# A change to a kernel

A Trainium2 kernel in raw Bass. Each change is traced through the code before it is run; then its result is given, and at the end why.

## The inputs

From the reference program:

~~~python
kernel_name = 'mk_flamingo_gated_d2_seqx_r4_1506d0'
~~~

The reference program's inputs, by name, type and shape:

~~~text
x: float32 [8, 256, 1024]
ctx_4096: float32 [8, 256, 1024]
g_xattn: float32 [2]
g_ffn: float32 [2]
L0_ffn_gate_w: float32 [16, 1024]
L0_ffn_u: float32 [1792, 1024]
L0_ffn_g: float32 [1792, 1024]
L0_ffn_d: float32 [1024, 1792]
L1_xattn_Wq: float32 [1024, 1024]
L1_xattn_bq: float32 [1024]
L1_xattn_Wk: float32 [1024, 1024]
L1_xattn_bk: float32 [1024]
L1_ffn_w_gate: float32 [512, 1024]
L1_ffn_s_wgate: float32 [512]
L1_ffn_w_up: float32 [512, 1024]
L1_ffn_s_wup: float32 [512]
L1_ffn_w_down: float32 [1024, 512]
L1_ffn_s_wdown: float32 [1024]
L1_ffn_inv_gate: float32 [1024]
L1_ffn_inv_up: float32 [1024]
L1_ffn_inv_inter: float32 [512]
~~~

## The kernel

This version passes the check below. Parts that the changes do not touch are left out, as marked.

~~~python
from contextlib import ExitStack, contextmanager
import numpy as np
import concourse.bass as bass
from concourse import mybir
from concourse.alu_op_type import AluOpType as ALU
F32 = mybir.dt.float32
F32R = mybir.dt.float32r
BF16 = mybir.dt.bfloat16
I32 = mybir.dt.int32
U32 = mybir.dt.uint32
ACT = mybir.ActivationFunctionType
AX_X = mybir.AxisListType.X
P = 128
B, L, D = 8, 256, 1024
# ... lines 15 to 22 left out
    held = []
    def take(name):
        held.append(nc.alloc_semaphore(name=name))
# ... lines 26 to 36 left out
def at_least(eng, sem, n):
    if not isinstance(n, int) or n > 0:
        eng.wait_ge(sem, n)
# ... lines 40 to 78 left out
def lag_attention(nc, x, ctx, gate, tables, Wq, Wq_home, X, scales_after, produced):
    C = 512
    with ExitStack() as ctx_:
        def sb(name, shape, dt=F32):
            return ctx_.enter_context(nc.sbuf_tensor("la_" + name, shape, dt))
        held = ctx_.enter_context(phase_semaphores(nc, reuse=True))
        def sem(name):
            return held("la_" + name)
        bank = [ctx_.enter_context(nc.psum_tensor(f"la_bank{i}", [P, 512], F32)) for i in range(8)]
# ... lines 88 to 107 left out
        tg = sb("tg", [P, 1])
# ... lines 109 to 112 left out
        ident = sb("ident", [P, P])
# ... lines 114 to 131 left out
        norm = BatchScale(nc, ctx_, "first_ln")
# ... lines 133 to 192 left out
        def _(pool):
# ... lines 194 to 217 left out
            def c_sums(u):
                at_least(pool, s["prods"], 4 * u + 2)
                at_least(pool, s["corr_pe"], 2 * u)
                pool.tensor_tensor(cs[:, 0, :], prod[:, 0, :], prod[:, 1, :], ALU.add).then_inc(s["sums"], 1)
                at_least(pool, s["prods"], 4 * u + 4)
                pool.tensor_tensor(cs[:, 1, :], prod[:, 2, :], prod[:, 3, :], ALU.subtract).then_inc(s["sums"], 1)
            def o_sum(u, i):
# ... lines 225 to 227 left out
                pool.tensor_tensor(osum[:, i, :], oprod[:, a, :], oprod[:, a + 1, :],
                                   ALU.add if i % 2 == 0 else ALU.subtract).then_inc(s["osums"], 1)
# ... lines 230 to 254 left out
        def _(act):
            act.wait_ge(s["gate_in"], 16)
            act.activation(tg[:], graw[:], ACT.Tanh).then_inc(s["tgd"], 1)
            act.wait_ge(s["consts"], 2)
            def normalise(u, b, h, j):
                at_least(act, s["spec_q"], u)
                tile = 2 * b + j
                xs = X[:, bass.ds(tile, 1), halfsl(h)]
                act.wait_ge(norm.ready, b + 1)
                scale, bias = norm.scale[:, bass.ds(tile, 1)], norm.shift[:, bass.ds(tile, 1)]
                act.activation(q_n[:, j, :], xs, ACT.Identity, scale=scale, bias=bias).then_inc(s["q_ready"], 1)
# ... lines 266 to 288 left out
            def exponent(u, c):
                at_least(act, s["maxed"], 4 * u + c + 1)
                at_least(act, s["wtr"], u)
                act.activation(wt[:, c, :], corr[:, c, :], ACT.Exp, bias=neg_max[:, c:c + 1]).then_inc(s["exed"], 1)
            def share(u, c):
                act.wait_ge(s["wrec"], 4 * u + c + 1)
                act.activation(wt[:, c, :], wt[:, c, :], ACT.Identity, scale=wrec[:, c:c + 1]).then_inc(s["wdone"], 1)
# ... lines 296 to 326 left out
        def _(dve):
# ... lines 328 to 335 left out
            def c_products(u, h):
# ... lines 337 to 339 left out
                for i, (qk, vk) in enumerate(((0, 0), (1, 2), (1, 1), (0, 2))):
                    dve.tensor_tensor(prod[:, i, :], bank[qk][:], v_spectrum(u, vk), ALU.mult).then_inc(s["prods"], 1)
            def top_lags(u, earlier, between):
                def finish(c, part):
# ... lines 344 to 350 left out
                    else:
                        dve.reciprocal(wrec[:, c:c + 1], wsum[:, c:c + 1]).then_inc(s["wrec"], 1)
                for c in range(4):
# ... lines 354 to 361 left out
                    dve.tensor_scalar(neg_max[:, c:c + 1], top[:, c, 0:1], -1.0, None, ALU.mult).then_inc(s["maxed"], 1)
# ... lines 363 to 382 left out
            def o_products(u, h):
# ... lines 384 to 386 left out
                for i, two in enumerate(pairs):
                    at_least(dve, s["osums"], 4 * u + (i - 1 if i >= 2 else 0))
                    for k, (vk, bk) in enumerate(two):
                        dve.tensor_tensor(oprod[:, 2 * (i % 2) + k, :], bank[bk][:], v_spectrum(u, vk),
                                          ALU.mult).then_inc(s["oprods"], 1)
            def add(u, b, h, j):
                at_least(dve, s["out_pe"], 2 * u + j + 1)
                xs = X[:, bass.ds(2 * b + j, 1), halfsl(h)]
                dve.scalar_tensor_tensor(out=xs, in0=bank[4 + j][:].rearrange("p (a c) -> p a c", a=1), scalar=tg[:, 0:1], in1=xs,
                                         op0=ALU.mult, op1=ALU.add).then_inc(s[f"added{j}"], 1)
# ... lines 397 to 429 left out
        def _(pe):
            pe.wait_ge(s["tab_in"], 16)
            pe.wait_ge(s["consts"], 1)
# ... lines 433 to 511 left out
class BatchScale:
    LINKS = 2
    STEPS = 8
    def __init__(self, nc, ctx, tag):
        def sb(name, shape):
            return ctx.enter_context(nc.sbuf_tensor(f"{tag}_{name}", shape, F32))
# ... lines 518 to 522 left out
        self.scale, self.shift = (sb(n, [P, TILES]) for n in ("scale", "shift"))
    def signal_with(self, sem):
        self.chain, self.var_ready, self.set, self.links, self.taken, self.ready = (
            sem(f"{self.tag}_{n}") for n in ("chain", "var_ready", "set", "links", "taken", "ready"))
    def prepare(self, pool):
        for column, value in ((self.power, -0.5), (self.eps, EPS), (self.less, -1.0), (self.half, -0.5), (self.more, 1.5), (self.one, 1.0)):
            pool.memset(column, value).then_inc(self.set, 1)
        pool.memset(self.other, 0.0).then_inc(self.taken, 1)
    def on_pool(self, pool, b, n=None):
        n = b if n is None else n
        if isinstance(n, int) and n == 0:
            pool.wait_ge(self.set, 6)
        pool.wait_ge(self.var_ready, n + 1)
        mean, variance = self.mv[:, :, 0], self.mv[:, :, 1]
        def link(i, out, one, two, op):
            pool.tensor_tensor(out, one, two, op).then_inc(self.links, 1)
            pool.wait_ge(self.links, self.STEPS * n + i)
        link(1, self.var, variance, self.eps, ALU.add)
        link(2, self.root, self.var, self.power, ALU.pow)
        link(3, self.step, self.root, self.root, ALU.mult)
        link(4, self.step, self.step, self.var, ALU.mult)
        link(5, self.step, self.step, self.half, ALU.mult)
        link(6, self.step, self.step, self.more, ALU.add)
        link(7, self.now, self.root, self.step, ALU.mult)
        link(8, self.var, mean, self.less, ALU.mult)
        pool.tensor_tensor(self.other, self.half, self.half, ALU.mult).then_inc(self.taken, 1)
        pool.tensor_tensor(self.scale[:, bass.ds(2 * b, 2)], self.now, self.one, ALU.mult)
        pool.tensor_tensor(self.shift[:, bass.ds(2 * b, 2)], self.var, self.now, ALU.mult).then_inc(self.ready, 1)
        pool.wait_ge(self.ready, n + 1)
    def variance(self, dve, X, b, n=None):
        n = b if n is None else n
        dve.memset(self.spare, 0.0)
        for j in range(2):
            for g in range(2):
                x = X[:, bass.ds(2 * b + j, 1), g * 512:(g + 1) * 512].rearrange("p o d -> p (o d)")
                last = dve.bn_stats(self.stats[:, j, g, :], x)
        last.then_inc(self.chain, 1)
        dve.wait_ge(self.chain, n + 1)
        dve.wait_ge(self.taken, n + 1)
        dve.memset(self.spare, 0.0)
        for j in range(2):
            last = dve.bn_aggr(self.mv[:, j, :], self.stats[:, j, :, :].rearrange("p a b -> p (a b)"))
        last.then_inc(self.var_ready, 1)
# ... lines 566 to 575 left out
def route(nc, gate_wT, X, norm, normal, listed, slots, weights, first_tile, Wk, W, M32, bk, bq,
          shift, key_bias, constant):
    with ExitStack() as ctx:
        def sb(name, shape, dt=F32):
            return ctx.enter_context(nc.sbuf_tensor("rt_" + name, shape, dt))
        held = ctx.enter_context(phase_semaphores(nc))
        def sem(name):
            return held("rt_" + name)
        RING = 4
        bank = [ctx.enter_context(nc.psum_tensor(f"rt_bank{i}", [P, 512], F32)) for i in range(8)]
# ... lines 586 to 589 left out
        ident = sb("ident", [P, P])
        before = sb("before", [P, P])
# ... lines 592 to 619 left out
        stored = [sem(f"stored{i}") for i in range(RING)]
        norm.signal_with(sem)
        block = ctx.enter_context(nc.Block())
        @block.sync
        def _(sp):
# ... lines 625 to 630 left out
            for t in range(TILES):
                sp.wait_ge(s["xn_ready"], t + 1)
                sp.dma_start(normal[t * P:(t + 1) * P, :], xn[:, t % RING, :]).then_inc(stored[t % RING], 16)
                if t % 2 == 1 and t // 2 + 1 < KD:
                    load_part(t // 2 + 1)
            for i in range(RING):
                sp.wait_ge(stored[i], 16 * (TILES // RING))
        @block.gpsimd
        def _(pool):
            pool.memset(ones[:], 1.0).then_inc(s["one"], 1)
            pool.wait_ge(s["one"], 1)
            pool.affine_select(out=ident[:], in_=ones[:], compare_op=ALU.is_equal, fill=0.0, base=0,
                               pattern=[[-1, P]], channel_multiplier=1).then_inc(s["consts"], 1)
            pool.affine_select(out=before[:], in_=ones[:], compare_op=ALU.is_gt, fill=0.0, base=0,
                               pattern=[[1, P]], channel_multiplier=-1).then_inc(s["consts"], 1)
            pool.iota(expert_i[:], pattern=[[1, EXPERTS]], base=0, channel_multiplier=0,
                      allow_small_or_imprecise_dtypes=True).then_inc(s["consts"], 1)
            pool.iota(token[:], pattern=[[P, TILES]], base=0, channel_multiplier=1,
                      allow_small_or_imprecise_dtypes=True).then_inc(s["consts"], 1)
            pool.iota(count_i[:], pattern=[[1, P]], base=0, channel_multiplier=0,
                      allow_small_or_imprecise_dtypes=True).then_inc(s["consts"], 1)
# ... lines 652 to 654 left out
        def _(act):
            def normalise(t):
                if t >= RING:
                    act.wait_ge(s["turned"], t - RING + 1)
                    act.wait_ge(stored[t % RING], 16 * (t // RING))
                if t == TILES - 2:
                    act.wait_ge(norm.ready, 1)
                act.activation(xn[:, t % RING, :], X[:, t, :], ACT.Identity, scale=norm.scale[:, t:t + 1],
                               bias=norm.shift[:, t:t + 1]).then_inc(s["xn_ready"], 1)
# ... lines 664 to 682 left out
        def _(dve):
# ... lines 684 to 686 left out
            dve.tensor_tensor(bb[:], b_raw[:, 0, :], b_raw[:, 1, :], ALU.mult).then_inc(s["dot"], 1)
            dve.wait_ge(s["dot"], 1)
            dve.tensor_reduce(b_sum[:], bb[:], AX_X, ALU.add).then_inc(s["dot"], 1)
# ... lines 690 to 705 left out
            def link(ins):
                nonlocal n
                n += 1
                ins.then_inc(s["chain"], 1)
                dve.wait_ge(s["chain"], n)
# ... lines 711 to 720 left out
            dve.wait_ge(s["consts"], 3)
# ... lines 722 to 726 left out
            dve.tensor_tensor(both[:], is_k[0][:], is_k[1][:], ALU.add).then_inc(s["chain"], 1)
# ... lines 728 to 746 left out
            link(dve.scalar_tensor_tensor(out=rank[:], in0=tiles_at[:, 0:EXPERTS].unsqueeze(1).broadcast_to([P, TILES, EXPERTS]),
                                          scalar=float(P), in1=rank[:], op0=ALU.mult, op1=ALU.add))
            for k in range(2):
                link(dve.tensor_tensor(is_k[k][:], is_k[k][:], rank[:], ALU.mult))
                link(dve.tensor_reduce(slot_f[:, :, k], is_k[k][:], AX_X, ALU.add))
# ... lines 752 to 756 left out
            dve.wait_ge(s["consts"], 5)
# ... lines 758 to 761 left out
            dve.tensor_tensor(by_token, by_token, token[:].unsqueeze(2).broadcast_to([P, TILES, 2 * ROW_TILES]), ALU.mult).then_inc(s["hot"], 1)
            for i in range(RING):
                dve.wait_ge(stored[i], 16 * (TILES // RING))
# ... lines 765 to 780 left out
        def _(pe):
            pe.wait_ge(s["consts"], 3)
            pe.wait_ge(s["gw_in"], 16)
            def turn(t, k):
                return pe.transpose(bank[2 * (t % 2) + k // 4][:, (k % 4) * P:(k % 4 + 1) * P],
                                    xn[:, t % RING, k * P:(k + 1) * P], ident[:])
            def sums():
                pe.wait_ge(s["chain"], 6)
# ... lines 789 to 833 left out
def experts(nc, gate_up, down, normal, listed, produced, first_tile, W, M32, M, features_T, fT, fT_parts):
    with ExitStack() as ctx:
        held = ctx.enter_context(phase_semaphores(nc))
        def sb(name, shape, dt=F32):
            return ctx.enter_context(nc.sbuf_tensor("ex_" + name, shape, dt))
        def sem(name):
            return held("ex_" + name)
        bank = [ctx.enter_context(nc.psum_tensor(f"ex_bank{i}", [P, 512], F32)) for i in range(8)]
# ... lines 842 to 844 left out
        dn = sb("dn", [INTER, SLOTS, D])
        small = sb("small", [P, 4], I32)
        current, nought, spare = small[:, 0:2], small[:, 2:3], small[:, 3:4]
        xr = sb("xr", [P, 2, D])
# ... lines 849 to 851 left out
        y, xs = W[1][:, 0, :], W[1][:, 1, :]
        ident = sb("ident", [P, P])
        names = """one consts current rows_ready rows_held turned xT_act xT_dve gate_done up_half up_done silu_done hT_ready down_done
# ... lines 855 to 867 left out
        def _(sp):
# ... lines 869 to 877 left out
            for e in range(EXPERTS):
                lo, hi = bounds(sp, e)
                with sp.Fori(lo, hi) as g:
                    row = sp.snap(g * P)
                    sp.wait_ge(s["y_dve"], g + 2)
                    sp.dma_start(produced[bass.ds(row, P), :], y[:]).then_inc(s["y_st"], 16)
# ... lines 884 to 887 left out
        def _(pool):
            pool.memset(ident[:], 1.0).then_inc(s["one"], 1)
            pool.wait_ge(s["one"], 1)
            pool.affine_select(out=ident[:], in_=ident[:], compare_op=ALU.is_equal, fill=0.0, base=0,
                               pattern=[[-1, P]], channel_multiplier=1).then_inc(s["consts"], 1)
            made = [0]
            def gather(g, half):
                made[0] += 2
                if isinstance(g, int):
# ... lines 897 to 899 left out
                pool.tensor_tensor(current[:, half:half + 1], listed[:, bass.ds(g, 1)], nought[:], ALU.add).then_inc(s["current"], 1)
                pool.wait_ge(s["current"], reached)
                pool.tensor_tensor(spare[:], nought[:], nought[:], ALU.add).then_inc(s["current"], 1)
                pool.indirect_dma_start(out=xr[:, half, :], out_offset=None, in_=normal,
                                        in_offset=bass.IndirectOffsetOnAxis(ap=current[:, half:half + 1], axis=0)).then_inc(arrived[half], 16)
# ... lines 905 to 923 left out
        def _(act):
# ... lines 925 to 934 left out
            def tile(g):
# ... lines 936 to 938 left out
                if isinstance(g, int) and g < KD:
                    part = merged_columns(g)
                    act.activation(M[0][part], M32[part], ACT.Copy).then_inc(s["m_hi"], 1)
                elif isinstance(g, int):
# ... lines 943 to 954 left out
            act.activation(sg[:, 0:1], ident[0:INTER, 0:1], ACT.Copy).then_inc(s["all_stored"], 1)
        @block.vector
        def _(dve):
# ... lines 958 to 962 left out
            def hold(g):
                dve.wait_ge(s["rows_ready"], g + 1)
                at_least(dve, s["turned"], 2 * g)
                dve.tensor_copy(xs, xr[:, bass.ds(g % 2, 1), :].rearrange("p o d -> p (o d)")).then_inc(s["rows_held"], 1)
# ... lines 967 to 971 left out
            def tile(g):
                dve.wait_ge(s["silu_done"], g + 1)
                dve.wait_ge(s["up_done"], g + 1)
                dve.tensor_tensor(hT[:], sg[:], bank[1][0:INTER, 0:P], ALU.mult).then_inc(s["hT_ready"], 1)
                rows_out(g + 1)
                hold(g + 2)
                if isinstance(g, int) and g < KD:
# ... lines 979 to 981 left out
                elif isinstance(g, int):
# ... lines 983 to 993 left out
        def _(pe):
            pe.wait_ge(s["consts"], 1)
            def turn(g):
                pe.wait_ge(s["rows_held"], g + 1)
                for k in range(KD):
                    m = pe.transpose(bank[2 + k // 4][:, (k % 4) * P:(k % 4 + 1) * P], xs[:, k * P:(k + 1) * P], ident[:])
# ... lines 1000 to 1028 left out
SCORE_SCALE = float(D) ** -0.5
def context_attention(nc, produced, slots, weights, ffn_gate, features, features_T, M, shift, key_bias, constant, gate, X,
                      after, ffn, xn, xT, fT, fT_parts):
    with ExitStack() as ctx:
        def sb(name, shape, dt=F32):
            return ctx.enter_context(nc.sbuf_tensor("xa_" + name, shape, dt))
        def pair(name, shape):
            return [sb(name + "_hi", shape, F32R), sb(name + "_lo", shape, F32R)]
        held = ctx.enter_context(phase_semaphores(nc, reuse=True))
        def sem(name):
            return held("xa_" + name)
        bank = [ctx.enter_context(nc.psum_tensor(f"xa_bank{i}", [P, 512], F32)) for i in range(8)]
        norm = BatchScale(nc, ctx, "ln")
        norm.signal_with(sem)
        after.signal_with(sem)
        got = ffn.rows
        gates = sb("gates", [P, 3])
        tg_ffn, tg, half_constant = gates[:, 0:1], gates[:, 1:2], gates[0:2, 2:3]
# ... lines 1047 to 1051 left out
        f = sb("f", [P, 2, D])
        pT = sb("pT", [P, 2, L])
        prob = xn[:, 0, 0:2 * L].rearrange("p (j l) -> p j l", j=2)
        ident = sb("ident", [P, P])
# ... lines 1056 to 1058 left out
        row_max, bias, row_sum, row_gain = (small[:, i, :] for i in range(4))
        names = """gate_in consts one tg_done xn_ready turned xT_act xT_dve g_pe g_out s_pe maxed exped p_turned pT_out
                   out_pe added nought at combined row_gate row_pe row_hi row_lo ones fT_in fT_hi fT_lo f_in chain gains""".split()
# ... lines 1062 to 1071 left out
        def _(sp):
            sp.dma_start(tg, column(gate, 1)).then_inc(s["gate_in"], 16)
            sp.dma_start(tg_ffn, column(ffn_gate, 0)).then_inc(s["gate_in"], 16)
# ... lines 1075 to 1082 left out
            for b in range(1, B):
                if b + 1 < B:
                    load_turned(b + 1)
                load_rows(b)
            sp.wait_ge(s["combined"], 4 * B)
            for i in range(2):
                sp.dma_start(got[i][:], ffn.smooth_rows[i]).then_inc(ffn.rows_in[i], 16)
        @block.gpsimd
        def _(pool):
            pool.memset(nought, 0).then_inc(s["nought"], 1)
            pool.wait_ge(s["nought"], 1)
            def gather(b, i):
# ... lines 1095 to 1098 left out
                pool.tensor_tensor(place, slots[:].rearrange("p t k -> p (t k)")[:, bass.ds(n, 1)], nought, ALU.add).then_inc(s["at"], 1)
                pool.wait_ge(s["at"], 2 * n + 1)
                pool.tensor_tensor(spare, nought, nought, ALU.add).then_inc(s["at"], 1)
                pool.indirect_dma_start(out=landing(b, i), out_offset=None, in_=produced,
                                        in_offset=bass.IndirectOffsetOnAxis(ap=place, axis=0)).then_inc(
# ... lines 1104 to 1106 left out
            pool.memset(ident[:], 1.0).then_inc(s["one"], 1)
            pool.wait_ge(s["one"], 1)
            pool.affine_select(out=ident[:], in_=ident[:], compare_op=ALU.is_equal, fill=0.0, base=0,
                               pattern=[[-1, P]], channel_multiplier=1).then_inc(s["consts"], 1)
            norm.prepare(pool)
            after.prepare(pool)
            gather(1, 0)
            gather(1, 1)
            norm.on_pool(pool, 0)
            gather(1, 2)
            gather(1, 3)
            for b in range(B):
                if b == 1:
                    for i in range(2):
                        pool.dma_start(ffn.held[i][:].rearrange("p (k n) -> p k n", k=KD),
                                       ffn.weights[i].rearrange("(k p) n -> p k n", p=P)).then_inc(ffn.weights_in, 16)
                if b + 1 < B:
                    norm.on_pool(pool, b + 1)
                for i in range(4):
                    if b + 2 < B:
                        gather(b + 2, i)
                if b + 1 < B:
                    after.on_pool(pool, b)
        @block.scalar
        def _(act):
# ... lines 1132 to 1135 left out
            def row_high(b):
                act.wait_ge(s["row_pe"], b + 1)
                at_least(act, s["s_pe"], b)
                act.activation(row[0][:], row_bank, ACT.Identity, bias=half_constant).then_inc(s["row_hi"], 1)
            def g_out(b, m):
                act.wait_ge(s["g_pe"], KD * b + m + 1)
                at_least(act, s["s_pe"], b)
                act.activation(G[:, m, :], bank[2 + m % 2][:, 0:L], ACT.Identity, bias=shift[:, m:m + 1]).then_inc(s["g_out"], 1)
            def normalise(b):
                act.wait_ge(norm.ready, b + 1)
# ... lines 1146 to 1148 left out
                for j in range(2):
                    tile = 2 * b + j
                    act.activation(xn[:, j, :], X[:, tile, :], ACT.Identity, scale=norm.scale[:, tile:tile + 1],
                                   bias=norm.shift[:, tile:tile + 1]).then_inc(s["xn_ready"], 1)
# ... lines 1153 to 1158 left out
            act.wait_ge(s["gate_in"], 32)
            act.activation(tg_ffn, tg_ffn, ACT.Tanh).then_inc(s["tg_done"], 1)
            act.activation(tg, tg, ACT.Tanh).then_inc(s["tg_done"], 1)
            act.wait_ge(s["consts"], 1)
            act.wait_ge(s["row_gate"], 2)
            act.activation(ones[:], ident[0:2, :], ACT.Identity, scale=0.0, bias=1.0).then_inc(s["ones"], 1)
# ... lines 1165 to 1171 left out
            for b in range(B):
                for j in range(2):
                    act.wait_ge(s["maxed"], 2 * b + j + 1)
                    act.activation(prob[:, j, :], bank[4 + j][:, 0:L], ACT.Exp, scale=SCORE_SCALE,
                                   bias=bias[:, j:j + 1]).then_inc(s["exped"], 1)
                if b + 1 < B:
# ... lines 1178 to 1183 left out
                if b + 1 < B:
# ... lines 1185 to 1189 left out
                if b + 2 < B:
                    features_high(b + 2)
        @block.vector
        def _(dve):
            dve.wait_ge(s["tg_done"], 2)
            dve.tensor_scalar(row_gate, row_gate, tg_ffn, None, ALU.mult).then_inc(s["row_gate"], 1)
            dve.tensor_scalar(half_constant, constant[0:2, :], 0.5, None, ALU.mult).then_inc(s["row_gate"], 1)
            dve.wait_ge(s["row_gate"], 2)
            def combine(b, i):
# ... lines 1199 to 1204 left out
                x = X[:, bass.ds(2 * b + i // 2, 1), :].rearrange("p o d -> p (o d)")
                dve.scalar_tensor_tensor(out=x, in0=landing(b, i), scalar=row_gate[:, bass.ds(n, 1)], in1=x,
                                         op0=ALU.mult, op1=ALU.add).then_inc(s["combined"], 1)
# ... lines 1208 to 1212 left out
            def row_low(b):
                dve.wait_ge(s["row_hi"], b + 1)
                at_least(dve, s["s_pe"], b)
                dve.scalar_tensor_tensor(out=row[1][:], in0=row_bank, scalar=half_constant,
                                         in1=row[0][:].bitcast(F32), op0=ALU.add, op1=ALU.subtract).then_inc(s["row_lo"], 1)
# ... lines 1218 to 1227 left out
            norm.variance(dve, X, 0)
# ... lines 1229 to 1234 left out
            for b in range(B):
                dve.wait_ge(s["s_pe"], b + 1)
                for j in range(2):
                    last = dve.tensor_reduce(row_max[:, j:j + 1], bank[4 + j][:, 0:L], AX_X, ALU.max)
                last.then_inc(s["chain"], 1)
                dve.wait_ge(s["chain"], b + 1)
                dve.tensor_scalar(bias, row_max, -SCORE_SCALE, None, ALU.mult).then_inc(s["maxed"], 2)
                if b + 1 < B:
                    row_low(b + 1)
                dve.wait_ge(s["exped"], 2 * b + 2)
                dve.tensor_reduce(row_sum, prob, AX_X, ALU.add).then_inc(s["gains"], 1)
                dve.wait_ge(s["gains"], 3 * b + 1)
                dve.reciprocal(row_sum, row_sum).then_inc(s["gains"], 1)
                dve.wait_ge(s["gains"], 3 * b + 2)
                dve.tensor_scalar(row_gain, row_sum, tg, None, ALU.mult).then_inc(s["gains"], 1)
                if b + 1 < B:
                    dve.wait_ge(s["combined"], 4 * (b + 2))
                    norm.variance(dve, X, b + 1)
                if b + 2 < B:
                    for i in range(4):
                        combine(b + 2, i)
                if b + 1 < B:
                    rows_out(b + 1)
                dve.wait_ge(s["gains"], 3 * b + 3)
                for i in range(4):
                    j, h = i // 2, i % 2
                    dve.wait_ge(s["out_pe"], 4 * b + i + 1)
                    x = X[:, 2 * b + j, h * 512:(h + 1) * 512]
                    dve.scalar_tensor_tensor(out=x, in0=bank[out_bank[i]][:], scalar=row_gain[:, j:j + 1], in1=x,
                                             op0=ALU.mult, op1=ALU.add).then_inc(s["added"], 1)
                if b + 2 < B:
                    features_low(b + 2)
                if b + 1 < B:
                    dve.wait_ge(s["added"], 4 * b + 4)
                    after.variance(dve, X, b)
        @block.tensor
        def _(pe):
            def turn(b):
                pe.wait_ge(s["row_lo"], b + 1)
                pe.wait_ge(s["consts"], 1)
                for j in range(2):
                    pe.wait_ge(s["xn_ready"], 2 * b + j + 1)
                    for k in range(KD):
                        mm = pe.transpose(bank[turned_bank[2 * j + k // 4]][:, (k % 4) * P:(k % 4 + 1) * P],
                                          xn[:, j, k * P:(k + 1) * P], ident[:])
                    mm.then_inc(s["turned"], 1)
            def row_term(b):
                at_least(pe, s["fT_lo"], 4 * b)
                for k in range(KD):
                    for part in range(2):
                        mm = pe.matmul(row_bank, key_bias[:, k, 2 * part:2 * part + 2], fT_parts[part][:, k, :],
                                       start=(k == 0 and part == 0), stop=(k == KD - 1 and part == 1))
                mm.then_inc(s["row_pe"], 1)
            def g_block(b, m):
                at_least(pe, s["g_out"], KD * b + m - 1)
                if m < 2:
                    at_least(pe, s["added"], 4 * (b - 1))
                at_least(pe, s["fT_lo"], 4 * b)
                for k in range(KD):
                    mm = split_product(pe, bank[2 + m % 2][:, 0:L], [M[part][:, k, m * P:(m + 1) * P] for part in range(2)],
                                       [fT_parts[part][:, k, :] for part in range(2)], k == 0, k == KD - 1)
                mm.then_inc(s["g_pe"], 1)
            def scores(b):
# ... lines 1298 to 1303 left out
                for j in range(2):
                    at_least(pe, s["added"], 4 * (b - 1) + j + 1)
                    for m in range(KD):
                        pe.matmul(bank[4 + j][:, 0:L], xT[:, m, j * P:(j + 1) * P], G[:, m, :], start=(m == 0), stop=False)
                    for part in range(2):
                        mm = pe.matmul(bank[4 + j][:, 0:L], ones[:], row[part][:], start=False, stop=(part == 1))
                mm.then_inc(s["s_pe"], 1)
            def turn_shares(b):
                pe.wait_ge(s["exped"], 2 * b + 2)
                for j in range(2):
                    for i in range(2):
                        mm = pe.transpose(bank[4][:, i * L + j * P:i * L + (j + 1) * P], prob[:, j, i * P:(i + 1) * P], ident[:])
                mm.then_inc(s["p_turned"], 1)
            def outputs(b):
                pe.wait_ge(s["pT_out"], b + 1)
                pe.wait_ge(s["f_in"], 16 * (b + 1))
                for i in range(4):
                    j, h = i // 2, i % 2
                    if i == 2 and b + 1 < B:
                        pe.wait_ge(s["g_out"], KD * (b + 2))
                    for k in range(2):
                        mm = pe.matmul(bank[out_bank[i]][:], pT[:, k, j * P:(j + 1) * P], f[:, k, h * 512:(h + 1) * 512], start=(k == 0), stop=(k == 1))
                    mm.then_inc(s["out_pe"], 1)
# ... lines 1327 to 1331 left out
            for b in range(B):
                if b + 1 < B:
# ... lines 1334 to 1337 left out
                if b + 1 < B:
                    for m in range(2, KD):
                        g_block(b + 1, m)
                    turn(b + 1)
                outputs(b)
                if b + 1 < B:
                    scores(b + 1)
HIDDEN = 512
QMAX = 127.0
SWIGLU_LIMIT = 10.0
def row(vector):
    return vector.rearrange("(a b) -> a b", a=1).partition_broadcast(P).rearrange("p a b -> p (a b)")
class Loaded:
    def __init__(self, nc, ctx, weights, smooth_rows):
        self.weights, self.smooth_rows = weights, smooth_rows
        def sb(name, shape, dt):
            return ctx.enter_context(nc.sbuf_tensor("ffn_" + name, shape, dt, side="right"))
        self.held = [sb(f"w{i}", [P, KD * HIDDEN], BF16) for i in range(2)]
        self.rows = [sb(f"row{i}", [P, D], F32) for i in range(2)]
        self.weights_in = ctx.enter_context(nc.semaphore("ffn_weights_in"))
        self.rows_in = [ctx.enter_context(nc.semaphore(f"ffn_rows_in{i}")) for i in range(2)]
def quantised_ffn(nc, ffn, w_down_T, s_gate, s_up, s_down, inv_inter, gate, X, norm, out):
    KH = HIDDEN // P
    with ExitStack() as ctx:
        def sb(name, shape, dt=F32):
            return ctx.enter_context(nc.sbuf_tensor("qf_" + name, shape, dt))
        held = ctx.enter_context(phase_semaphores(nc))
        def sem(name):
            return held("qf_" + name)
        bank = [ctx.enter_context(nc.psum_tensor(f"qf_bank{i}", [P, 512], F32)) for i in range(8)]
        w_g, w_u = ffn.held
        w_d = sb("w_d", [P, KD * HIDDEN], BF16)
        smooth = ffn.rows
        smooth_h = sb("smooth_h", [P, HIDDEN])
        scale_w = [sb("scale_wg", [P, HIDDEN]), sb("scale_wu", [P, HIDDEN])]
        scale_d = sb("scale_wd", [P, D])
        tg = sb("tg", [P, 1])
# ... lines 1375 to 1396 stand in the diff
        vec_in = [sem(f"vec_in{i}") for i in range(6)]
        norm.signal_with(sem)
        block = ctx.enter_context(nc.Block())
        def pipeline(eng, step):
            def one(t):
                step(lambda off: t + off if not isinstance(t, int) or 0 <= t + off < TILES else None)
            for t in range(-3, 3):
                one(t)
            with eng.Fori(3, TILES - 3) as t:
# ... lines 1406 to 1411 stand in the diff
        def _(sp):
            sp.dma_start(tg[:], column(gate, 1)).then_inc(s["gate_in"], 16)
            def load_row(i, t, v):
                sp.dma_start(t[:], row(v)).then_inc(vec_in[i], 16)
            load_row(2, scale_w[0], s_gate)
            load_row(3, scale_w[1], s_up)
            load_row(4, smooth_h, inv_inter)
            load_row(5, scale_d, s_down)
# ... lines 1420 to 1426 stand in the diff
            pool.memset(minus_magic[:], -MAGIC).then_inc(s["consts"], 1)
            pool.memset(plus_magic[:], MAGIC).then_inc(s["consts"], 1)
            pool.memset(ident[:], 1.0).then_inc(s["one"], 1)
# ... lines 1430 to 1452 stand in the diff
                    pool.wait_ge(s["hidden_b"], m + 1)
                    at_least(pool, s["magic_h"], m)
                    pool.tensor_tensor(hs[:], hidden_b[:], smooth_h[:], ALU.mult).then_inc(s["hs"], 1)
# ... lines 1456 to 1471 stand in the diff
                    act.activation(hq[:], hs[:], ACT.Identity, scale=inv_h[:, 0:1], bias=plus_magic[:, 0:1]).then_inc(s["magic_h"], 1)
                if m is not None:
                    act.wait_ge(s["gated"], m + 1)
                    act.activation(bank[4][:], gated[:], ACT.Silu).then_inc(s["silu"], 1)
                if d is not None:
                    act.wait_ge(s["turned_h"], d + 1)
                    at_least(act, s["down_pe"], 2 * d)
                    act.activation(q_h[:].rearrange("p k t -> p (k t)"), bank[6][:], ACT.Identity, bias=minus_magic[:, 0:1]).then_inc(s["qh_ready"], 1)
                if f is not None:
                    for i in range(4):
                        act.wait_ge(s["turned_g"] if i < 2 else s["turned_u"], f + 1)
                        at_least(act, s["gate_pe"] if i < 2 else s["up_pe"], f)
# ... lines 1484 to 1501 stand in the diff
                if isinstance(e, int) and e == 0:
                    dve.wait_ge(vec_in[5], 16)
                    dve.wait_ge(s["tg_done"], 1)
                    dve.tensor_scalar(scale_d[:], scale_d[:], tg[:, 0:1], None, ALU.mult).then_inc(s["scale_d_ready"], 1)
                    dve.wait_ge(s["scale_d_ready"], 1)
# ... lines 1507 to 1514 stand in the diff
                    dve.scalar_tensor_tensor(out=gated[:], in0=bank[4][:], scalar=scale_x[:, bass.ds(m, 1), 0],
                                             in1=scale_w[0][:], op0=ALU.mult, op1=ALU.mult).then_inc(s["gated"], 1)
                if m is not None:
                    dve.wait_ge(s["up_pe"], m + 1)
                    dve.scalar_tensor_tensor(out=up[:], in0=bank[5][:], scalar=scale_x[:, bass.ds(m, 1), 1],
# ... lines 1520 to 1539 stand in the diff
                    dve.wait_ge(s["hchain"], 2 * m + 1)
                    dve.tensor_scalar(scale_h[:, bass.ds(m, 1)], peak_h[:], 1.0 / QMAX, 1e-8, ALU.mult, ALU.max).then_inc(s["hchain"], 1)
                    dve.wait_ge(s["hchain"], 2 * m + 2)
                    dve.memset(spare[:], 0.0)
                    dve.reciprocal(inv_h[:], scale_h[:, bass.ds(m, 1)]).then_inc(s["scale_h"], 1)
            pipeline(dve, step)
        @block.tensor
        def _(pe):
            pe.wait_ge(s["consts"], 3)
            def step(on):
                f, m, d = on(1), on(0), on(-1)
                if isinstance(m, int) and m == 0:
                    pe.wait_ge(ffn.weights_in, 32)
                if isinstance(d, int) and d == 0:
                    pe.wait_ge(s["w_d_in"], 16)
# ... lines 1555 to 1561 stand in the diff
                if d is not None:
                    pe.wait_ge(s["magic_h"], d + 1)
                    at_least(pe, s["y_ready"], 2 * d)
                    for k in range(KH):
                        mm = pe.transpose(bank[6][:, k * P:(k + 1) * P], hq[:, k * P:(k + 1) * P], ident[:])
                    mm.then_inc(s["turned_h"], 1)
                if f is not None:
                    for i, name in enumerate("gu"):
# ... lines 1570 to 1576 stand in the diff
                    for i in range(2):
                        for k in range(KH):
                            mm = pe.matmul(bank[7 - i][:], q_h[:, k, :], w_d[:, k * D + i * 512:k * D + (i + 1) * 512],
                                           start=(k == 0), stop=(k == KH - 1))
                        mm.then_inc(s["down_pe"], 1)
            pipeline(pe, step)
OUTPUT = (B, L, D)
def build(nc, x, ctx, ctx_T, g_xattn, g_ffn, router_T, gate_up, down, Wq, bq, Wk, bk, w_gate_T, w_up_T, w_down_T,
          s_gate, s_up, s_down, inv_gate, inv_up, inv_inter, tables, out):
    normal = nc.dram_tensor("normal", (TILES * P, D), F32, kind="Internal").ap()
    produced = nc.dram_tensor("produced", (MAX_TILES * P, D), F32, kind="Internal").ap()
    with ExitStack() as stack:
        def sb(name, shape, dt=F32):
            return stack.enter_context(nc.sbuf_tensor(name, shape, dt))
        shift = sb("shift", [P, KD])
        key_bias = sb("key_bias", [P, KD, 4], F32R)
        constant = sb("constant", [P, 1])
        X = sb("X", [P, TILES, D])
        running = BatchScale(nc, stack, "running_ln")
        with ExitStack() as projection:
            def with_guest(name, guest):
                at = -(-nc.sbuf_base // 32) * 32
                owner = projection.enter_context(nc.sbuf_tensor(name, [P, KD, D], F32R))
                return owner, nc.alloc_sbuf_tensor_at(guest, [P, KD, D], F32, offset=at)
            M_hi, Wq_home = with_guest("M_hi", "Wq")
            lag_attention(nc, x, ctx, g_xattn, tables, Wq, Wq_home, X, running, produced)
            M_lo, M32 = with_guest("M_lo", "M32")
            slots = projection.enter_context(nc.sbuf_tensor("slots", [P, TILES, 2], U32))
            weights = projection.enter_context(nc.sbuf_tensor("weights", [P, TILES, 2], F32))
            first_tile = projection.enter_context(nc.sbuf_tensor("first_tile", [P, EXPERTS + 1], I32))
            with ExitStack() as lists:
                listed = lists.enter_context(nc.sbuf_tensor("listed", [P, ROW_TILES], I32))
                at = -(-nc.sbuf_base // 32) * 32
                W = [Wq_home, lists.enter_context(nc.sbuf_tensor("Wk", [P, KD, D], F32))]
                def quarter(name, i, dt=F32):
                    return nc.alloc_sbuf_tensor_at(name, [P, KD, L], dt, offset=at + i * 2 * D * 4)
                xn = W[1][:, 0:2, :]
                fT, fT_parts, xT = quarter("fT", 1), [quarter("fT_high", 2, F32R), quarter("fT_low", 1, F32R)], quarter("xT", 3)
                route(nc, router_T, X, running, normal, listed, slots, weights, first_tile, Wk, W, M32, bk, bq,
                      shift, key_bias, constant)
                experts(nc, gate_up, down, normal, listed, produced, first_tile, W, M32, [M_hi, M_lo], ctx_T, fT, fT_parts)
                ffn = Loaded(nc, stack, (w_gate_T, w_up_T), (row(inv_gate), row(inv_up)))
                context_attention(nc, produced, slots, weights, g_ffn, ctx, ctx_T, [M_hi, M_lo], shift, key_bias, constant, g_xattn, X, running, ffn,
                                  xn, xT, fT, fT_parts)
        quantised_ffn(nc, ffn, w_down_T, s_gate, s_up, s_down, inv_inter, g_ffn, X, running, out)
def kernel(**inputs):
# ... lines 1623 to 1630 left out
    laid_out = {
# ... lines 1632 to 1634 left out
        "down": a["L0_ffn_d"].reshape(D, EXPERTS, INTER).transpose(1, 2, 0),
        "Wq": a["L1_xattn_Wq"], "bq": columns(a["L1_xattn_bq"]), "Wk": a["L1_xattn_Wk"], "bk": columns(a["L1_xattn_bk"]),
        "w_gate_T": a["L1_ffn_w_gate"].T, "w_up_T": a["L1_ffn_w_up"].T, "w_down_T": a["L1_ffn_w_down"].T,
# ... lines 1638 to 1649 left out
~~~

## The check

Each version is built for the chip and then run in the instruction-level simulator with its race detector on. The run must end, and the outputs must be finite and agree with the reference within bounds. A version can fail by a data race, a semaphore race, a deadlock, NaN or inf, wrong values, a read of memory that it has not written, or a refusal by the build. The simulator fills memory that was never written with NaN and refuses most reads of bytes that still belong to an earlier tile.

## Change 1, to the kernel above

~~~diff
--- before.py
+++ after.py
@@ -1375,22 +1375,23 @@
         ident = sb("ident", [P, P])
         minus_magic = sb("minus_magic", [P, 1])
         plus_magic = sb("plus_magic", [P, 1])
-        xf = sb("xf", [P, D], BF16)
-        xs = [sb("xs_g", [P, D]), sb("xs_u", [P, D])]
-        xq = [sb("xq_g", [P, D]), sb("xq_u", [P, D])]
+        xf = sb("xf", [P, 2, D], BF16)
+        xs = [sb("xs_g", [P, 2, D]), sb("xs_u", [P, 2, D])]
+        xq = [sb("xq_g", [P, 2, D]), sb("xq_u", [P, 2, D])]
         q = [sb("q_g", [P, KD, P], BF16), sb("q_u", [P, KD, P], BF16)]
-        peak, inv_x = (sb(n, [P, 2]) for n in ("peak", "inv_x"))
+        peak = sb("peak", [P, 2])
+        inv_x = sb("inv_x", [P, 2, 2])
         scale_x = sb("scale_x", [P, TILES, 2])
         gated, up = (sb(n, [P, HIDDEN]) for n in ("gated", "up"))
-        hidden_b = sb("hidden_b", [P, HIDDEN], BF16)
+        product, hidden_b = (sb(n, [P, HIDDEN], BF16) for n in ("product", "hidden_b"))
         hs = sb("hs", [P, HIDDEN])
         hq = sb("hq", [P, HIDDEN])
         peak_h, inv_h = (sb(n, [P, 1]) for n in ("peak_h", "inv_h"))
         spare = sb("spare", [P, 1])
         scale_h = sb("scale_h", [P, TILES])
         q_h = sb("q_h", [P, KH, P], BF16)
-        y = sb("y", [P, D])
-        final = sb("final", [P, D])
+        y = sb("y", [P, 2, D])
+        final = sb("final", [P, 2, D])
         names = """gate_in w_d_in scale_d_ready one consts tg_done xf_ready xg_ready xu_ready chain scale_ready magic_x turned_g turned_u q_ready gate_pe up_pe gated silu up hidden hidden_b hs hchain scale_h magic_h
                    turned_h qh_ready down_pe y_ready added stored""".split()
         s = {n: sem(n) for n in names}
@@ -1406,6 +1407,8 @@
                 one(t)
             for t in range(TILES - 3, TILES + 2):
                 one(t)
+        def turn_of(buffer, t):
+            return tile_of(buffer, t % 2)
         def tile_of(tensor, t):
             return tensor[:, bass.ds(t, 1), :].rearrange("p o d -> p (o d)")
         @block.sync
@@ -1420,7 +1423,7 @@
             ov = out.rearrange("b (j p) d -> (b j) p d", p=P)
             with sp.Fori(0, TILES) as t:
                 sp.wait_ge(s["added"], t + 1)
-                sp.dma_start(ov[bass.ds(t, 1)].rearrange("o p d -> p (o d)"), final[:]).then_inc(s["stored"], 16)
+                sp.dma_start(ov[bass.ds(t, 1)].rearrange("o p d -> p (o d)"), turn_of(final, t)).then_inc(s["stored"], 16)
             sp.wait_ge(s["stored"], 16 * TILES)
         @block.gpsimd
         def _(pool):
@@ -1430,23 +1433,25 @@
             pool.wait_ge(s["one"], 1)
             pool.affine_select(out=ident[:], in_=ident[:], compare_op=ALU.is_equal, fill=0.0, base=0,
                                pattern=[[-1, P]], channel_multiplier=1).then_inc(s["consts"], 1)
-            pool.dma_start(w_d[:].rearrange("p (k n) -> p k n", k=KH), w_down_T.rearrange("(k p) n -> p k n", p=P)).then_inc(s["w_d_in"], 16)
-            norm.prepare(pool)
             for i in range(2):
                 pool.wait_ge(ffn.rows_in[i], 16)
             def step(on):
                 a, m, e = on(2), on(0), on(-2)
-                if isinstance(a, int) and a == 2:
-                    norm.on_pool(pool, B - 1, 0)
                 if a is not None:
                     for i, ready in enumerate(("xg_ready", "xu_ready")):
+                        if isinstance(a, int) and a == 0 and i == 1:
+                            continue
                         pool.wait_ge(s["xf_ready"], a + 1)
-                        at_least(pool, s["magic_x"], 2 * (a - 1) + i + 1 if not (isinstance(a, int) and a == 0) else 0)
-                        pool.tensor_tensor(xs[i][:], xf[:], smooth[i][:], ALU.mult).then_inc(s[ready], 1)
+                        at_least(pool, s["magic_x"], 2 * (a - 2) + i + 1)
+                        pool.tensor_tensor(turn_of(xs[i], a), turn_of(xf, a), smooth[i][:], ALU.mult).then_inc(s[ready], 1)
+                if isinstance(a, int) and a == 1:
+                    pool.dma_start(w_d[:].rearrange("p (k n) -> p k n", k=KH), w_down_T.rearrange("(k p) n -> p k n", p=P)).then_inc(s["w_d_in"], 16)
+                    norm.prepare(pool)
+                    norm.on_pool(pool, B - 1, 0)
                 if e is not None:
                     pool.wait_ge(s["y_ready"], 2 * e + 2)
-                    at_least(pool, s["stored"], 16 * e)
-                    pool.tensor_tensor(final[:], y[:], tile_of(X, e), ALU.add).then_inc(s["added"], 1)
+                    at_least(pool, s["stored"], 16 * (e - 1))
+                    pool.tensor_tensor(turn_of(final, e), turn_of(y, e), tile_of(X, e), ALU.add).then_inc(s["added"], 1)
                 if m is not None:
                     if isinstance(m, int) and m == 0:
                         pool.wait_ge(vec_in[4], 16)
@@ -1456,16 +1461,14 @@
             pipeline(pool, step)
         @block.scalar
         def _(act):
-            act.wait_ge(s["gate_in"], 16)
-            act.activation(tg[:], tg[:], ACT.Tanh).then_inc(s["tg_done"], 1)
-            act.wait_ge(s["consts"], 3)
             def step(on):
                 a, f, m, d = on(3), on(1), on(0), on(-1)
                 if f is not None:
                     for i in range(2):
                         act.wait_ge(s["scale_ready"], f + 1)
-                        at_least(act, s[("turned_g", "turned_u")[i]], f)
-                        act.activation(xq[i][:], xs[i][:], ACT.Identity, scale=inv_x[:, i:i + 1], bias=plus_magic[:, 0:1]).then_inc(s["magic_x"], 1)
+                        at_least(act, s[("turned_g", "turned_u")[i]], f - 1)
+                        act.activation(turn_of(xq[i], f), turn_of(xs[i], f), ACT.Identity, scale=turn_of(inv_x, f)[:, i:i + 1],
+                                       bias=plus_magic[:, 0:1]).then_inc(s["magic_x"], 1)
                 if d is not None:
                     act.wait_ge(s["scale_h"], d + 1)
                     at_least(act, s["turned_h"], d)
@@ -1484,18 +1487,26 @@
                         act.activation(q[i // 2][:, 4 * (i % 2):4 * (i % 2) + 4, :].rearrange("p k t -> p (k t)"), bank[i][:],
                                        ACT.Identity, bias=minus_magic[:, 0:1]).then_inc(s["q_ready"], 1)
                 if a is not None:
-                    at_least(act, s["xg_ready"], a)
-                    at_least(act, s["xu_ready"], a)
+                    at_least(act, s["xg_ready"], a - 1)
+                    at_least(act, s["xu_ready"], a - 1)
                     if not isinstance(a, int) or a >= TILES - 2:
                         act.wait_ge(norm.ready, 1)
-                    act.activation(xf[:], tile_of(X, a), ACT.Identity,
+                    act.activation(turn_of(xf, a), tile_of(X, a), ACT.Identity,
                                    scale=norm.scale[:, bass.ds(a, 1)], bias=norm.shift[:, bass.ds(a, 1)]).then_inc(s["xf_ready"], 1)
+                if isinstance(a, int) and a == 1:
+                    act.wait_ge(s["gate_in"], 16)
+                    act.activation(tg[:], tg[:], ACT.Tanh).then_inc(s["tg_done"], 1)
+                    act.wait_ge(s["consts"], 3)
             pipeline(act, step)
         @block.vector
         def _(dve):
-            norm.variance(dve, X, B - 1, 0)
+            dve.wait_ge(ffn.rows_in[1], 16)
+            dve.wait_ge(s["xf_ready"], 1)
+            dve.tensor_tensor(turn_of(xs[1], 0), turn_of(xf, 0), smooth[1][:], ALU.mult).then_inc(s["xu_ready"], 1)
             def step(on):
                 a, m, e = on(2), on(0), on(-2)
+                if isinstance(a, int) and a == 1:
+                    norm.variance(dve, X, B - 1, 0)
                 if isinstance(m, int) and m == 0:
                     dve.wait_ge(vec_in[2], 16)
                     dve.wait_ge(vec_in[3], 16)
@@ -1507,8 +1518,8 @@
                 if e is not None:
                     for i in range(2):
                         dve.wait_ge(s["down_pe"], 2 * e + i + 1)
-                        at_least(dve, s["added"], e)
-                        dve.scalar_tensor_tensor(out=y[:, i * 512:(i + 1) * 512], in0=bank[7 - i][:], scalar=scale_h[:, bass.ds(e, 1)],
+                        at_least(dve, s["added"], e - 1)
+                        dve.scalar_tensor_tensor(out=turn_of(y, e)[:, i * 512:(i + 1) * 512], in0=bank[7 - i][:], scalar=scale_h[:, bass.ds(e, 1)],
                                                  in1=scale_d[:, i * 512:(i + 1) * 512], op0=ALU.mult, op1=ALU.mult).then_inc(s["y_ready"], 1)
                 if m is not None:
                     dve.wait_ge(s["gate_pe"], m + 1)
@@ -1520,20 +1531,20 @@
                                              in1=scale_w[1][:], op0=ALU.mult, op1=ALU.mult).then_inc(s["up"], 1)
                     dve.wait_ge(s["silu"], m + 1)
                     dve.wait_ge(s["up"], m + 1)
-                    dve.tensor_tensor(bank[5][:], bank[4][:], up[:], ALU.mult).then_inc(s["hidden"], 1)
+                    dve.tensor_tensor(product[:], bank[4][:], up[:], ALU.mult).then_inc(s["hidden"], 1)
                     dve.wait_ge(s["hidden"], m + 1)
                     at_least(dve, s["hs"], m)
-                    dve.tensor_scalar(hidden_b[:], bank[5][:], SWIGLU_LIMIT, -SWIGLU_LIMIT, ALU.min, ALU.max).then_inc(s["hidden_b"], 1)
+                    dve.tensor_scalar(hidden_b[:], product[:], SWIGLU_LIMIT, -SWIGLU_LIMIT, ALU.min, ALU.max).then_inc(s["hidden_b"], 1)
                 if a is not None:
                     for i, ready in enumerate(("xg_ready", "xu_ready")):
                         dve.wait_ge(s[ready], a + 1)
-                        dve.tensor_reduce(peak[:, i:i + 1], xs[i][:], AX_X, ALU.max, apply_absolute_value=True).then_inc(s["chain"], 1)
+                        dve.tensor_reduce(peak[:, i:i + 1], turn_of(xs[i], a), AX_X, ALU.max, apply_absolute_value=True).then_inc(s["chain"], 1)
                     dve.wait_ge(s["chain"], 3 * a + 2)
                     scale_now = scale_x[:, bass.ds(a, 1), :].rearrange("p o c -> p (o c)")
                     dve.tensor_scalar(scale_now, peak[:], 1.0 / QMAX, 1e-8, ALU.mult, ALU.max).then_inc(s["chain"], 1)
                     dve.wait_ge(s["chain"], 3 * a + 3)
                     dve.memset(spare[:], 0.0)
-                    dve.reciprocal(inv_x[:], scale_now).then_inc(s["scale_ready"], 1)
+                    dve.reciprocal(turn_of(inv_x, a), scale_now).then_inc(s["scale_ready"], 1)
                 if m is not None:
                     dve.wait_ge(s["hs"], m + 1)
                     dve.tensor_reduce(peak_h[:], hs[:], AX_X, ALU.max, apply_absolute_value=True).then_inc(s["hchain"], 1)
@@ -1555,7 +1566,7 @@
                 if m is not None:
                     for i, (w, done) in enumerate(((w_g, "gate_pe"), (w_u, "up_pe"))):
                         pe.wait_ge(s["q_ready"], 4 * m + 2 * i + 2)
-                        at_least(pe, s[("hidden", "hidden_b")[i]], m)
+                        at_least(pe, s[("hidden", "up")[i]], m)
                         for k in range(KD):
                             mm = pe.matmul(bank[4 + i][:], q[i][:, k, :], w[:, k * HIDDEN:(k + 1) * HIDDEN], start=(k == 0), stop=(k == KD - 1))
                         mm.then_inc(s[done], 1)
@@ -1570,7 +1581,7 @@
                         pe.wait_ge(s["magic_x"], 2 * f + i + 1)
                         at_least(pe, s["q_ready"], 4 * f)
                         for k in range(KD):
-                            mm = pe.transpose(bank[2 * i + k // 4][:, (k % 4) * P:(k % 4 + 1) * P], xq[i][:, k * P:(k + 1) * P], ident[:])
+                            mm = pe.transpose(bank[2 * i + k // 4][:, (k % 4) * P:(k % 4 + 1) * P], turn_of(xq[i], f)[:, k * P:(k + 1) * P], ident[:])
                         mm.then_inc(s["turned_" + name], 1)
                 if d is not None:
                     pe.wait_ge(s["qh_ready"], d + 1)
~~~

### Trace

1. The diff in order.
 - Buffers: `xf`, `xs`, `xq`, `y`, `final` and `inv_x` gain a second slot. `product` is new in bf16.
 - `turn_of(buffer, t)` picks slot `t % 2`.
 - Sync: stores `turn_of(final, t)`; semaphore `stored` stays single.
 - Pool: skips (a=0, i=1). The `magic_x` distance becomes a-2 and `stored` becomes e-1. The `w_d` load, `norm.prepare` and `norm.on_pool` move after a=1.
 - Scalar: tanh and the `consts` wait move after a=1. `turned_*` becomes f-1 and `xg_ready`/`xu_ready` become a-1.
 - Vector: makes `xs[1]` tile 0 itself, incrementing `xu_ready`. `variance` moves to a=1. `added` becomes e-1, and `product` replaces bank 5.
 - Tensor: bank 5 is released by `up`; transposes read `turn_of(xq[i], f)`.

2. Space. Per partition in KiB: `X` 64, ffn weights 16, ffn rows 8, `w_d` 8, `smooth_h` 2, `scale_w` 4, `scale_d` 4, `ident` 0.5, `xf` 4, `xs` 16, `xq` 16, `q` 4, `gated`/`up` 4, `product`/`hidden_b` 2, `hs`/`hq` 4, `q_h` 1, `y` 8, `final` 8. The sum is 173.5 plus small tensors, far under about 208.

3. Start-up order: can it deadlock? Scalar at t=-3 makes `xf` 0, and at t=-2 makes `xf` 1 without a positive wait. It then waits `gate_in` 16 and `consts` 3. Pool issues its three `consts` increments before any step, and sync loads `tg` first. Pool at t=-1 (a=1) prepares the norm, raising `taken` to 1, then waits `var_ready` 1. Vector at t=-2 (a=0) needs `xg_ready` 1, which Pool gives at its own a=0. At t=-1 Vector runs `variance`, which waits `taken` 1, then gives `var_ready`. Its later wait for `xg_ready` 2 was already served before Pool's norm. No cycle. `norm.ready` is only waited for at a >= 14, and the norm writes only `scale[:, 14:16]` and `shift[:, 14:16]`, which scalar reads of earlier tiles do not touch.

4. `xs`/`xq`/`inv_x` reuse. Pool writes `xs[i]` tile 2 after `magic_x` >= 2*0+i+1. Scalar's increments alternate i=0, i=1 in order, so that is the read of tile 0. Scalar writes `xq[i]` for f=2 after `turned` >= 1, tile 0 transposed. `inv_x` tile 2 is written by Vector after `xu_ready` 3, which Pool gives after `magic_x` 2, so both reads of slot 0 are done. These close.

5. PSUM. Bank 4 for m+1 waits `hidden` >= m+1, after the last read of bank 4. Bank 5 waits `up` >= m+1; the product no longer lands there, so `up` is its only reader. `product` is written by Vector and read after `hidden` m+1. One PSUM input and a bf16 SBUF output are legal. Closes.

6. `xu_ready` now has two producers. Vector: `dve.tensor_tensor(turn_of(xs[1], 0), ...).then_inc(s["xu_ready"], 1)`. Pool at a=1, i=1: `.then_inc(s[ready], 1)`. Is Pool's first increment ordered after Vector's? Pool at a=1 waits `xf_ready` >= 2 and `magic_x` >= 2*(-1)+2 = 0, which is skipped. Scalar's `xf` 1 waits `xg_ready` >= 0 and `xu_ready` >= 0, both skipped. Nothing in that chain depends on Vector's multiply.
 So Vector's a=0 wait, `dve.wait_ge(s["xu_ready"], 1)`, can be met by Pool's increment for tile 1 instead of its own for tile 0. In likely timing Vector's one multiply ends before Pool's three, but no edge enforces it. The Trainium skill says that the DRAIN does not make a same-engine read-after-write safe, so program order is no replacement for that wait. From a=2 on, Pool waits `magic_x` 2, behind `scale_ready` 1, so only the first pair is unordered.

7. `stored` with two slots of `final`. Sync, per t: `sp.wait_ge(s["added"], t + 1)`, then a DMA with `then_inc(s["stored"], 16)`, and no wait between stores. Pool: `at_least(pool, s["stored"], 16 * (e - 1))`.
 - e=0: wait -16, skipped; `added` 1; store 0 is issued from slot 0.
 - e=1: wait 0, skipped; `added` 2; store 1 may be issued from slot 1 while store 0 is in flight.
 - e=2: wait 16, then overwrite slot 0. Is 16 proof that store 0 is finished? Both stores feed one semaphore. The Trainium skill's DMA page says that a DMA's engines finish independently with +1 each, that completion is not FIFO per issuing engine, and that with two DMAs sharing one semaphore an early share of the second can fill the count of the first.
 The wait can therefore be met by different mixes of increments, such as 12 from store 0 and 4 from store 1. Before the change the distance was `16 * e`, so store e-1 had fully landed before the next `added`, and only one store was in flight. In a middle trip, e=8 waits 112: stores 0 to 5 are known complete from the wait 96 at e=7 only if that wait was exact, and stores 6 and 7 may both be in flight. The final `16 * TILES` = 256 wait is exact. `route` in the same file keeps `stored{i}` per ring slot for this pattern.

8. `y`: Vector writes tile e after `added` >= e-1, so tile e-2 has been read by Pool; two slots fit. `xf` tile 2 waits `xg_ready` and `xu_ready` >= 1; the second inherits step 6, though scalar's prior `scale_ready` 1 wait stands behind Vector's in-order work.

9. The remaining operands are sound: `t % 2` on a loop value is the form `g % 2` already used in `hold`. `turn_of(inv_x, f)[:, i:i + 1]` is [P, 1]. `w_d_in` is still waited for at d=0.

10. Ranking. Step 6 is met first, at tile 0: two unordered increments against a wait for 1. Step 7 follows at e=2 and recurs throughout the loop: a wait for 16 with two DMAs able to fill it. Both have the form of a wait that different increments can meet. The data hazards on `xs[1]` slot 0 and `final` slot 0 follow only from those ambiguous waits. Values in the usual timing would be right, so the forecast is a semaphore race.

Verdict before the run: it fails with a semaphore race (chance of passing: 7 in 100).

### Result

The version was refused by the build.

~~~text
AssertionError: a register-held lhsT / LDWEIGHTS address is not supported with float32 operands
  line 1593, in _: pipeline(pe, step)
  line 1407, in pipeline: one(t)
  line 1403, in one: step(lambda off: t + off if not isinstance(t, int) or 0 <= t + off < TILES else None)
  line 1584, in step: mm = pe.transpose(bank[2 * i + k // 4][:, (k % 4) * P:(k % 4 + 1) * P], turn_of(xq[i], f)[:, k * P:(k + 1) * P], ident[:])
~~~

## Trying a fix

Line 1407 is `one(t)` in the `Fori` body, so `f` is held in a register there. `turn_of(xq[i], f)` gives the fp32 `pe.transpose` a stationary operand at `f % 2`, the register-held lhsT address that the build refuses. The change to `xq` and this transpose set it off; the peeled tiles have integer slots. While this stays an fp32 `pe.transpose`, a repair must supply a fixed address. One `xq` slot does: in its preceding step Scalar already waits for `turned_g` and `turned_u` at `f` before converting tile f-1, so `xq` was already free. The other printed stationary operands, `q`, `hq` and `q_h`, are fixed. The build stopped before steps 6 and 7 could be tested, and both hold by their counts. Pool must wait for Vector's `xu_ready` before adding to it, and each store for the stores before it, as two loop-indexed `stored` semaphores would need a known parity.

~~~diff
--- before.py
+++ after.py
@@ -1378,5 +1378,5 @@
         xf = sb("xf", [P, 2, D], BF16)
         xs = [sb("xs_g", [P, 2, D]), sb("xs_u", [P, 2, D])]
-        xq = [sb("xq_g", [P, 2, D]), sb("xq_u", [P, 2, D])]
+        xq = [sb("xq_g", [P, D]), sb("xq_u", [P, D])]
         q = [sb("q_g", [P, KD, P], BF16), sb("q_u", [P, KD, P], BF16)]
         peak = sb("peak", [P, 2])
@@ -1424,4 +1424,5 @@
             with sp.Fori(0, TILES) as t:
                 sp.wait_ge(s["added"], t + 1)
+                at_least(sp, s["stored"], 16 * t)
                 sp.dma_start(ov[bass.ds(t, 1)].rearrange("o p d -> p (o d)"), turn_of(final, t)).then_inc(s["stored"], 16)
             sp.wait_ge(s["stored"], 16 * TILES)
@@ -1441,4 +1442,5 @@
                     for i, ready in enumerate(("xg_ready", "xu_ready")):
                         if isinstance(a, int) and a == 0 and i == 1:
+                            pool.wait_ge(s["xu_ready"], 1)
                             continue
                         pool.wait_ge(s["xf_ready"], a + 1)
@@ -1467,6 +1469,6 @@
                     for i in range(2):
                         act.wait_ge(s["scale_ready"], f + 1)
-                        at_least(act, s[("turned_g", "turned_u")[i]], f - 1)
-                        act.activation(turn_of(xq[i], f), turn_of(xs[i], f), ACT.Identity, scale=turn_of(inv_x, f)[:, i:i + 1],
+                        at_least(act, s[("turned_g", "turned_u")[i]], f)
+                        act.activation(xq[i][:], turn_of(xs[i], f), ACT.Identity, scale=turn_of(inv_x, f)[:, i:i + 1],
                                        bias=plus_magic[:, 0:1]).then_inc(s["magic_x"], 1)
                 if d is not None:
@@ -1582,5 +1584,5 @@
                         at_least(pe, s["q_ready"], 4 * f)
                         for k in range(KD):
-                            mm = pe.transpose(bank[2 * i + k // 4][:, (k % 4) * P:(k % 4 + 1) * P], turn_of(xq[i], f)[:, k * P:(k + 1) * P], ident[:])
+                            mm = pe.transpose(bank[2 * i + k // 4][:, (k % 4) * P:(k % 4 + 1) * P], xq[i][:, k * P:(k + 1) * P], ident[:])
                         mm.then_inc(s["turned_" + name], 1)
                 if d is not None:
~~~

The fp32 transpose again reads a fixed address. Pool's first `xu_ready` increment now follows Vector's, which needs only `rows_in[1]` and `xf_ready` 1, so no cycle forms. Store t waits for `16 * t`, so its increments follow all that Pool's wait for `16 * (e - 1)` counts, while both `final` slots stay in use. SBUF falls by 8 KiB. The remaining risk is the build meeting the extra register-held operands, or an ordering in left-out lines; a pass is likely. Chance of passing: 84 in 100.

The patched version passed the check.

The pass confirms the patch as one: the build takes the fixed `xq` address, and the check finds no race or deadlock; it was not run on a chip. The `xu_ready` wait and the store wait were never tested apart. The fault is cured at the price of `xq`'s second slot and of two stores in flight. "The other printed stationary operands" holds for `quantised_ffn`; other phases print more. A fixed copy, as in `hold`, was another place to mend.

## Why change 1 failed

The deciding rule comes from the build's message: TensorE's float32 stationary operand may not have its address in a register. A transpose is a matmul whose data operand here is the lhsT.

Before the change `xq[i][:, k * P:(k + 1) * P]` was a fixed address in every trip, so the loop's tile number never entered the operand.

On a chip. The build refuses this version, so no program exists and nothing reaches a chip.

The trace in hindsight. Step 9 went wrong. It closed the operands with "`t % 2` on a loop value is the form `g % 2` already used in `hold`". That use is a VectorE `tensor_copy`, not a TensorE stationary operand. Legality was carried from one engine to another unchecked, and step 4 checked only the timing of `xq`.

Step 3 also errs where it says that `norm.ready` is only waited for at a >= 14. The test `not isinstance(a, int) or a >= TILES - 2` makes Scalar wait in every trip of the `Fori` loop, which starts at a = 6. No cycle follows, because Pool's norm at a=1 needs nothing from those trips.

The printed code showed the contrast. `hold` copies the register-selected `xr` into the fixed `xs`, and `turn` transposes `xs[:, k * P:(k + 1) * P]`. That pattern hints at the limit; the message states it.

The faults of steps 6 and 7 hold on the printed code, but no run showed either. The patched version has neither: Pool waits for `s["xu_ready"]` at 1 before its first increment, and Sync waits for `16 * t` before it issues store t, so both slots of `final` can stay. The ranking in step 10 still fails, because a build refusal comes before any race.

To carry over. When a float32 buffer that TensorE transposes, or uses as lhsT, gains a slot index, check whether that index is a loop register in any trip. The builder refuses such an address even though the same indexing is accepted on VectorE.
